# A change to a kernel

A Trainium2 kernel in raw Bass. Each change is traced through the code before it is run; then its result is given, and at the end why.

## The inputs

From the reference program:

~~~python
kernel_name = 'mk_macaron_d1_jaxref_r8_ab15b7'
~~~

The reference program's inputs, by name, type and shape:

~~~text
L0_attn_x: float32 [32, 256, 128]
L0_attn_Wqkv: float32 [384, 128]
L0_attn_bqkv: float32 [384]
L0_attn_Wout: float32 [128, 128]
L0_attn_bout: float32 [128]
L0_attn_proj: float32 [16, 8, 64]
L0_ffn_W1: float32 [128, 512]
L0_ffn_b1: float32 [512]
L0_ffn_W2: float32 [512, 128]
L0_ffn_b2: float32 [128]
L0_ffn_ln_gamma: float32 [128]
L0_ffn_ln_beta: float32 [128]
L0_ffn_Wr: float32 [128, 8]
L0_ffn_br: float32 [8]
~~~

## The kernel

This version passes the check below. Parts that the changes do not touch are left out, as marked.

~~~python
import math
from contextlib import ExitStack
import concourse.bass as bass
from concourse import mybir
F32 = mybir.dt.float32
F16 = mybir.dt.float16
F32R = mybir.dt.float32r
I32 = mybir.dt.int32
ALU = mybir.AluOpType
ACT = mybir.ActivationFunctionType
AX_X = mybir.AxisListType.X
P = 128
EPS = 1e-5
DELTA = 1e-6
LOG2E = math.log2(math.e)
SCALE, SPARSITY = 0.8, 0.1
class Steps:
    def __init__(self, eng, sem, before):
        self.eng, self.sem, self.before, self.n = eng, sem, before, 0
    def __call__(self, ins):
        self.n += 1
        ins.then_inc(self.sem, 1)
        self.eng.wait_ge(self.sem, self.before + self.n)
def macaron_kernel(nc, x_in, Wqkv, bqkv, Wout, bout, proj, W1, b1, W2, b2, gamma, beta, Wr, br, out):
    B, S, C = x_in.shape
    H, D, M = proj.shape
    FF = W1.shape[1]
    E = Wr.shape[1]
    G = B * S // P
    SUB = 4
    T = SUB * P
    NT = G // SUB
    NSEQ = T // S
    FC = FF // P
    K2 = 2 * FC
    PAIRS = H // 2
    COMBOS = NSEQ * H
    HG = 4
    GROUPS = H // HG
    VW = 32
    AW = S + P
    assert C == P and H * D == P and S == 2 * P and 2 * M == P and NSEQ == 2 and FC == 4
    x_dram = x_in.rearrange("b (g p) c -> p (b g) c", p=P)
    out_dram = out.rearrange("b (g p) c -> p (b g) c", p=P)
    with ExitStack() as ctx:
        def sb(name, shape, dt=F32):
            return ctx.enter_context(nc.sbuf_tensor(name, shape, dt))
        def bank(name):
            return ctx.enter_context(nc.psum_tensor(name, [P, 512], F32))
        def sem(name):
            return ctx.enter_context(nc.semaphore(name))
        x = sb("x_all", [P, G, C])
        ident = sb("ident", [P, P])
# ... lines 54 to 58 left out
        wqkv_sb = sb("wqkv_sb", [P, 3, C])
        wout_sb = sb("wout_sb", [P, C])
        bqk_sb = sb("bqk_sb", [P, 2])
        proj_bd = sb("proj_blockdiag", [P, H * M])
        wr_sb = sb("wr_sb", [P, E])
        gamma_sb = sb("gamma_sb", [P, 1])
        beta_sb = sb("beta_sb", [P, 1])
        bv_rows = sb("bv_rows", [P, C])
        bout_rows = sb("bout_rows", [P, C])
        br_rows = sb("br_rows", [P, E])
        wv_t = sb("wv_t", [P, C])
        wout_t = sb("wout_t", [P, C])
        feat_w = sb("feat_w", [P, 2, H * M])
        feat_h = sb("feat_h", [P, 2, H * M], F32R)
        feat_l = sb("feat_l", [P, 2, H * M], F32R)
        w1h = [sb("w1h_clean", [P, FC, P], F32R), sb("w1h_perturbed", [P, FC, P], F32R)]
        w1l = [sb("w1l_clean", [P, FC, P], F32R), sb("w1l_perturbed", [P, FC, P], F32R)]
        feat_b = sb("feat_b", [P, PAIRS, 2])
        wr_g = sb("wr_g", [P, VW])
        beta_wide = sb("beta_wide", [P, P])
        wr_l = sb("wr_l", [P, E])
        logit_b = sb("logit_b", [P, E])
        BITS = 31
# ... lines 82 to 113 left out
        two = sb("two", [P, SUB, E])
# ... lines 115 to 121 left out
        prob = sb("prob", [P, 2, SUB])
        hid = [sb(f"hid{i}", [P, T]) for i in range(4)]
        yT = [sb(f"yT{i}", [P, T]) for i in range(2)]
        qf = [sb(f"qf{i}", [P, T]) for i in range(2)]
        kf = [sb(f"kf{i}", [P, T]) for i in range(2)]
        v_aug = sb("v_aug", [P, SUB, H, VW])
        aw = [sb(f"aw{i}", [P, AW]) for i in range(4)]
# ... lines 129 to 133 left out
        bk = [bank(f"bank{i}") for i in range(8)]
        X_BANK = bk[7]
        CNT_BANK = [bk[4], bk[5]]
        TOT_BANK = [bk[6], bk[7]]
        H_BANK = [bk[0], bk[1], bk[2]]
        Y_BANK = [bk[3], bk[4]]
        YTOK_BANK = bk[5]
        L_BANK = bk[6]
        Q_BANK, KEY_BANK = bk[0], bk[1]
        S_BANK = [bk[2], bk[3], bk[4]]
        C_BANK = bk[5]
        T_BANK = bk[6]
# ... lines 146 to 148 left out
        cols_loaded = sem("cols_loaded")
        x0_loaded = sem("x0_loaded")
        x_loaded = sem("x_loaded")
        proj_zeroed = sem("proj_zeroed")
# ... lines 153 to 156 left out
        setup_copied = sem("setup_copied")
# ... lines 158 to 163 left out
        bits_ready = sem("bits_ready")
        logit_b_psum = sem("logit_b_psum")
        logit_b_copied = sem("logit_b_copied")
        feat_w_psum = sem("feat_w_psum")
        perturb_step = sem("perturb_step")
        weights_ready = sem("weights_ready")
        stats_step = sem("stats_step")
# ... lines 171 to 175 left out
        xnT_ready = sem("xnT_ready")
        xnTh_step = sem("xnTh_step")
        xnT_split = sem("xnT_split")
        feat_w_copied = sem("feat_w_copied")
        w1h_ready = sem("w1h_ready")
        w1h_p_ready = sem("w1h_p_ready")
        clean_ready = sem("clean_ready")
        feat_w_ready = sem("feat_w_ready")
        b_ready = sem("b_ready")
        ratio_step = sem("ratio_step")
        rstd2_ready = sem("rstd2_ready")
# ... lines 187 to 196 left out
        y_ready = sem("y_ready")
        ytok_psum = sem("ytok_psum")
        y_added = sem("y_added")
        feat_psum = sem("feat_psum")
        feat_ready = sem("feat_ready")
        v_psum = sem("v_psum")
        v_ready = sem("v_ready")
# ... lines 204 to 213 left out
        attn_added = sem("attn_added")
        bout_added = sem("bout_added")
        stored = sem("stored")
        N_W, N_COLS, N_B, N_X = 3, 7 + H, FC + 3, 5
        XL = (G - SUB) // N_X
        block = ctx.enter_context(nc.Block())
        @block.sync
        def _(sp):
            sp.dma_start(w1[0][:, :, :], W1.rearrange("h (c f) -> h c f", c=FC)).then_inc(w1_loaded, 16)
            sp.dma_start(w2[0][:, :, :], W2.rearrange("(c f) h -> f c h", c=FC)).then_inc(w2_loaded, 16)
            sp.dma_start(wqkv_sb[:, :, :], Wqkv.rearrange("(a o) c -> o a c", a=3)).then_inc(w_loaded, 16)
            sp.dma_start(wout_sb[:, :], Wout).then_inc(w_loaded, 16)
            sp.dma_start(wr_sb[:, :], Wr).then_inc(w_loaded, 16)
            sp.dma_start(x[:, 0:SUB, :], x_dram[:, 0:SUB, :]).then_inc(x0_loaded, 16)
            sp.wait_ge(proj_zeroed, 1)
            for h in range(H):
                sp.dma_start(proj_bd[h * D:(h + 1) * D, h * M:(h + 1) * M], proj[h]).then_inc(cols_loaded, 16)
            for lo in range(SUB, G, XL):
                sp.dma_start(x[:, lo:lo + XL, :], x_dram[:, lo:lo + XL, :]).then_inc(x_loaded, 16)
            with sp.Fori(0, NT) as i:
                sp.wait_ge(y_added, 2 * (i + NT) + 3)
                sp.dma_start(out_dram[:, bass.ds(i * SUB, SUB), :], x[:, bass.ds(i * SUB, SUB), :]).then_inc(stored, 16)
            sp.wait_ge(stored, 16 * NT)
        @block.scalar
        def _(act):
            column = lambda v: v.rearrange("(f a) -> f a", a=1)
            row = lambda v, n: v.rearrange("(a c) -> a c", a=1).to_broadcast([P, n])
            for c in range(FC):
                act.dma_start(b1c[0][:, c:c + 1], column(b1[c * P:(c + 1) * P])).then_inc(b_loaded, 16)
            act.dma_start(b2c[0][:, :], column(b2)).then_inc(b_loaded, 16)
            act.dma_start(ab1_row[:, :], row(b1, FF)).then_inc(b_loaded, 16)
            act.dma_start(ab2_row[:, :], row(b2, C)).then_inc(b_loaded, 16)
            for a in range(2):
                act.dma_start(bqk_sb[:, a:a + 1], column(bqkv[a * C:(a + 1) * C])).then_inc(cols_loaded, 16)
            act.dma_start(gamma_sb[:, :], column(gamma)).then_inc(cols_loaded, 16)
            act.dma_start(beta_sb[:, :], column(beta)).then_inc(cols_loaded, 16)
            act.dma_start(bv_rows[:, :], row(bqkv[2 * C:3 * C], C)).then_inc(cols_loaded, 16)
            act.dma_start(bout_rows[:, :], row(bout, C)).then_inc(cols_loaded, 16)
            act.dma_start(br_rows[:, :], row(br, E)).then_inc(cols_loaded, 16)
            def xnT_copy(n):
                act.wait_ge(xnT_psum, n + 1)
                nc.scalar.copy(xnT[:, :], X_BANK[:, :]).then_inc(xnT_ready, 1)
            def ffn_body(t, n):
                for k in range(K2):
                    e, c = divmod(k, FC)
                    if k == FC and isinstance(t, int) and t == 0:
                        act.wait_ge(b_ready, 1)
                    if k == 6:
                        xnT_copy(n + 1)
                    act.wait_ge(hid_psum, K2 * t + k + 1)
                    if k >= 4:
                        act.wait_ge(hid_used, K2 * t + k - 3)
                    nc.scalar.activation(hid[k % 4][:, :], H_BANK[k % 3][:, :], ACT.Gelu_apprx_tanh,
                                         bias=b1c[e][:, c:c + 1]).then_inc(hid_ready, 1)
                    if k == 1:
                        act.wait_ge(logT_psum, t + 1)
                        nc.scalar.copy(logT[:, :], L_BANK[:, 0:P]).then_inc(logT_ready, 1)
                    if k == 5:
                        act.wait_ge(hid_used, K2 * t + FC)
                        nc.scalar.activation(yT[0][:, :], Y_BANK[0][:, :], ACT.Identity,
                                             bias=b2c[0][:, 0:1]).then_inc(y_ready, 1)
                act.wait_ge(hid_used, K2 * (t + 1))
                nc.scalar.activation(yT[1][:, :], Y_BANK[1][:, :], ACT.Identity,
                                     bias=b2c[1][:, 0:1]).then_inc(y_ready, 1)
            def features(i, p):
                for a, (src, dst) in enumerate(((Q_BANK, qf), (KEY_BANK, kf))):
                    act.wait_ge(feat_psum, 2 * PAIRS * i + 2 * p + a + 1)
                    if p >= 2 and a == 0:
                        act.wait_ge(score_psum, COMBOS * i + 4 * (p - 1))
                    nc.scalar.activation(dst[p % 2][:, :], src[:, :], ACT.Relu,
                                         bias=feat_b[:, p, a:a + 1]).then_inc(feat_ready, 1)
            def ctx_copy(i, g):
                act.wait_ge(aw_used, COMBOS * i + 8 * (g + 1))
                nc.scalar.copy(ctxT[g % 2][:, :], C_BANK[:, :]).then_inc(ctxT_ready, 1)
            def ctxn_copy(i):
                act.wait_ge(ctxnT_psum, i + 1)
                nc.scalar.copy(ctxnT[:, :], T_BANK[:, :]).then_inc(ctxnT_ready, 1)
            def attn_body(i, n, first):
                for p in range(PAIRS):
                    features(i, p)
                    if p == 2 and not first:
                        ctxn_copy(i - 1)
                    if p >= 3 and p % 2 == 1:
                        ctx_copy(i, (p - 3) // 2)
                xnT_copy(n + 1)
                ctx_copy(i, GROUPS - 1)
            act.wait_ge(b_loaded, 16 * N_B)
            nc.scalar.activation(gelu_warm[:, :], b2c[0][:, :], ACT.Gelu_apprx_tanh)
            with act.Fori(0, BITS) as b:
                for g in range(2):
                    act.wait_ge(cnt_psum, 2 * b + g + 1)
                    nc.scalar.copy(cnt[g][:, :], CNT_BANK[g][:, 0:2]).then_inc(cnt_ready, 1)
            xnT_copy(0)
            act.wait_ge(setup_psum, 1)
            nc.scalar.copy(wv_t[:, :], bk[0][:, 0:P]).then_inc(setup_copied, 1)
            nc.scalar.copy(wout_t[:, :], bk[0][:, P:2 * P]).then_inc(setup_copied, 1)
            nc.scalar.copy(feat_b[:, :, :].rearrange("p a b -> p (a b)"), bk[1][:, 0:2 * PAIRS]).then_inc(setup_copied, 1)
            for a in range(2):
                act.wait_ge(feat_w_psum, a + 1)
                for half in range(2):
                    cols = slice(half * 512, (half + 1) * 512)
                    nc.scalar.copy(feat_h[:, a, cols], bk[2 + half][:, :]).then_inc(feat_w_copied, 1)
                    nc.scalar.copy(feat_w[:, a, cols], bk[2 + half][:, :]).then_inc(feat_w_copied, 1)
            ffn_body(0, 0)
            with act.Fori(1, NT) as i:
                ffn_body(i, i)
            attn_body(0, NT, True)
            with act.Fori(1, NT) as i:
                attn_body(i, i + NT, False)
            ctxn_copy(NT - 1)
            with act.Fori(0, NT) as i:
                ffn_body(i + NT, i + 2 * NT)
        @block.gpsimd
        def _(pool):
            nc.gpsimd.memset(proj_bd[:, :], 0.0).then_inc(proj_zeroed, 1)
            nc.gpsimd.memset(ident[:, :], 0.0).then_inc(const_step, 1)
            nc.gpsimd.memset(causal[:, :], 1.0).then_inc(const_step, 1)
            nc.gpsimd.memset(v_aug[:, :, :, :], 0.0).then_inc(const_step, 1)
            nc.gpsimd.memset(wr_g[:, :], 0.0).then_inc(const_step, 1)
            nc.gpsimd.memset(minus_half[:, :], -0.5).then_inc(const_step, 1)
            nc.gpsimd.memset(eps_tile[:, :], EPS).then_inc(const_step, 1)
            nc.gpsimd.memset(two[:, :, :], 2.0).then_inc(const_step, 1)
            nc.gpsimd.memset(ones16[:, :], 1.0).then_inc(const_step, 1)
            pool.wait_ge(const_step, 8)
            nc.gpsimd.affine_select(out=ident[:, :], in_=ident[:, :], compare_op=ALU.not_equal, fill=1.0,
                                    base=0, pattern=[[-1, P]], channel_multiplier=1).then_inc(const_step, 1)
# ... lines 340 to 351 left out
            def rstd_pow(n):
                pool.wait_ge(stats_ready, n + 1)
                step = Steps(pool, norm_step, 1 * n)
                step(nc.gpsimd.tensor_tensor(var_eps[:, :], mv[:, :, 1], eps_tile[:, :], ALU.add))
                nc.gpsimd.tensor_tensor(rstd[:, :], var_eps[:, :], minus_half[:, :], ALU.pow).then_inc(rstd_ready, 1)
            def ffn_body(t, n):
                pool.wait_ge(rstd_ready, n + 1)
                step = Steps(pool, ratio_step, 3 * t)
                step(nc.gpsimd.tensor_tensor(ratio[:, :], mv[:, :, 1], rstd[:, :], ALU.mult))
                step(nc.gpsimd.tensor_tensor(ratio[:, :], ratio[:, :], rstd[:, :], ALU.mult))
                step(nc.gpsimd.tensor_tensor(ratio[:, :], ratio[:, :], eps_tile[:, :], ALU.add))
                nc.gpsimd.tensor_tensor(rstd2[:, :], ratio[:, :], minus_half[:, :], ALU.pow).then_inc(rstd2_ready, 1)
                rstd_pow(n + 1)
                pool.wait_ge(z_ready, t + 1)
                nc.gpsimd.tensor_tensor(ez[:, :, :], two[:, :, :], z[:, :, :], ALU.pow).then_inc(ez_ready, 1)
            def attn_body(i, n):
                pool.wait_ge(xn_ready, n + 1)
                xt = x[:, bass.ds(i * SUB, SUB), :]
                nc.gpsimd.tensor_tensor(xt, xt, bout_rows[:, :].unsqueeze(1).to_broadcast([P, SUB, C]),
                                        ALU.add).then_inc(bout_added, 1)
                rstd_pow(n + 1)
            rstd_pow(0)
            pool.wait_ge(w1_loaded, 16)
            nc.gpsimd.tensor_copy(w1h[0][:, :, :], w1[0][:, :, :]).then_inc(w1h_ready, 1)
            pool.wait_ge(w1h_ready, 1)
            nc.gpsimd.tensor_tensor(w1l[0][:, :, :], w1[0][:, :, :], w1h[0][:, :, :].bitcast(F32),
                                    ALU.subtract).then_inc(clean_ready, 1)
            for a in range(2):
                pool.wait_ge(feat_w_copied, 4 * (a + 1))
                nc.gpsimd.tensor_tensor(feat_l[:, a, :], feat_w[:, a, :], feat_h[:, a, :].bitcast(F32),
                                        ALU.subtract).then_inc(feat_w_ready, 1)
            pool.wait_ge(cols_loaded, 16 * N_COLS)
            with pool.Fori(0, NT) as i:
                ffn_body(i, i)
            with pool.Fori(0, NT) as i:
                attn_body(i, i + NT)
# ... lines 388 to 390 left out
        def _(dve):
            V = nc.vector
            setup = Steps(dve, setup_step, 0)
            flat = "p c f -> p (c f)"
            def magnitude(dst, src):
                return V.tensor_scalar(dst.bitcast(I32), src.bitcast(I32), 0x7FFFFFFF, None, ALU.bitwise_and)
            def changed(n):
                return max(1, int(n * SPARSITY / 2))
# ... lines 399 to 403 left out
            def compare(g):
                for col in range(2):
                    last = V.tensor_scalar(below[g][:, col, :], mag[g][:, :], trial[g][:, col:col + 1].bitcast(F32),
                                           None, ALU.is_lt)
                last.then_inc(mask_ready, 1)
            def accept(g, b, before):
                dve.wait_ge(tot_ready, before + 1)
                for col, most in enumerate((changed(C * FF) - 1, C * FF - changed(C * FF))):
                    last = V.tensor_scalar(keep[g][:, col:col + 1], TOT_BANK[g][:, col:col + 1], float(most),
                                           bits_f[:, bass.ds(b, 1)], ALU.is_le, ALU.mult)
                return last
            def stats(n, tile):
                for g in range(SUB):
                    V.bn_stats(bn6[:, g, :], x[:, bass.ds(tile * SUB + g, 1), :]).then_inc(stats_step, 1)
                dve.wait_ge(stats_step, SUB * (n + 1))
                V.memset(spare[:, :], 0.0)
                for g in range(SUB):
                    last = V.bn_aggr(mv[:, g, :], bn6[:, g, :])
                last.then_inc(stats_ready, 1)
# ... lines 423 to 442 left out
            def normalise(n, tile):
                dve.wait_ge(rstd_ready, n + 1)
                for g in range(SUB):
                    last = V.tensor_scalar(xn[:, g, :], x[:, bass.ds(tile * SUB + g, 1), :], mv[:, g, 0:1],
                                           rstd[:, g:g + 1], ALU.subtract, ALU.mult)
                last.then_inc(xn_ready, 1)
            def split_xnT(n):
                dve.wait_ge(xnT_ready, n + 1)
                V.tensor_copy(xnTh[:, :], xnT[:, :]).then_inc(xnTh_step, 1)
                dve.wait_ge(xnTh_step, n + 1)
                V.tensor_tensor(xnTl[:, :], xnT[:, :], xnTh[:, :].bitcast(F32), ALU.subtract).then_inc(xnT_split, 1)
            def add_expert(t, e, tile):
                dve.wait_ge(ytok_psum, 2 * t + e + 1)
                for g in range(SUB):
                    xt = x[:, bass.ds(tile * SUB + g, 1), :]
                    last = V.scalar_tensor_tensor(out=xt, in0=YTOK_BANK[:, g * P:(g + 1) * P],
                                                  scalar=prob[:, e, g:g + 1], in1=xt, op0=ALU.mult, op1=ALU.add)
                last.then_inc(y_added, 1)
            def ffn_body(t, n, tile, following, before):
                if before is not None:
                    add_expert(t - 1, 1, before)
                dve.wait_ge(rstd2_ready, t + 1)
                stats(n + 1, following)
                dve.wait_ge(z_psum, t + 1)
                step = Steps(dve, z_step, 3 * t)
                raw = L_BANK[:, P:2 * P].rearrange("p (g w) -> p g w", g=SUB)[:, :, 0:E]
                step(V.tensor_tensor(z[:, :, :], raw, rstd2[:, :].unsqueeze(2).to_broadcast([P, SUB, E]), ALU.mult))
                step(V.tensor_tensor(z[:, :, :], z[:, :, :], logit_b[:, :].unsqueeze(1).to_broadcast([P, SUB, E]), ALU.add))
                step(V.tensor_reduce(zmax[:, :], z[:, :, :], AX_X, ALU.max))
                V.tensor_tensor(z[:, :, :], z[:, :, :], zmax[:, :].unsqueeze(2).to_broadcast([P, SUB, E]),
                                ALU.subtract).then_inc(z_ready, 1)
                dve.wait_ge(xnT_psum, n + 1)
                normalise(n + 1, following)
                dve.wait_ge(ez_ready, t + 1)
                step = Steps(dve, prob_step, 4 * t)
                step(V.tensor_reduce(esum[:, :], ez[:, :, 1:E], AX_X, ALU.add))
                step(V.tensor_tensor(etot[:, :], esum[:, :], ez[:, :, 0], ALU.add))
                step(V.reciprocal(erec[:, :], etot[:, :]))
                V.scalar_tensor_tensor(out=prob[:, 0, :], in0=ez[:, :, 0], scalar=0.5, in1=erec[:, :],
                                       op0=ALU.mult, op1=ALU.mult)
                step(V.scalar_tensor_tensor(out=prob[:, 1, :], in0=esum[:, :], scalar=0.5, in1=erec[:, :],
                                            op0=ALU.mult, op1=ALU.mult))
                dve.wait_ge(hid_psum, K2 * (t + 1))
                split_xnT(n + 1)
                add_expert(t, 0, tile)
            def scores_masked(i, m):
                dve.wait_ge(score_psum, COMBOS * i + m + 1)
                if m >= 4:
                    dve.wait_ge(aw_used, COMBOS * i + m - 3)
                V.tensor_tensor(aw[m % 4][:, :], S_BANK[m % 3][:, 0:AW], causal[:, :], ALU.mult).then_inc(aw_ready, 1)
            def ctx_normalised(i, g):
                dve.wait_ge(ctok_psum, GROUPS * i + g + 1)
                raw = T_BANK[:, :].rearrange("p (s j w) -> p s j w", s=SUB, j=HG)
                step = Steps(dve, norm_ctx_step, 2 * (GROUPS * i + g))
                step(V.tensor_scalar(den[:, :, :], raw[:, :, :, D], DELTA, None, ALU.add))
                step(V.reciprocal(rden[:, :, :], den[:, :, :]))
                part = ctxn[:, :, g * HG * D:(g + 1) * HG * D].rearrange("p s (j d) -> p s j d", j=HG)
                V.tensor_tensor(part, raw[:, :, :, 0:D], rden[:, :, :].unsqueeze(3).to_broadcast([P, SUB, HG, D]),
                                ALU.mult).then_inc(ctxn_ready, 1)
            def attn_finished(i, tile):
                dve.wait_ge(attn_psum, i + 1)
                dve.wait_ge(bout_added, i + 1)
                xt = x[:, bass.ds(tile * SUB, SUB), :]
                V.tensor_tensor(xt, X_BANK[:, :].rearrange("p (s c) -> p s c", s=SUB), xt, ALU.add).then_inc(attn_added, 1)
            def attn_body(i, n, following, before):
                dve.wait_ge(v_psum, i + 1)
                V.tensor_tensor(v_aug[:, :, :, 0:D], X_BANK[:, :].rearrange("p (s h d) -> p s h d", s=SUB, h=H),
                                bv_rows[:, :].rearrange("p (h d) -> p h d", h=H).unsqueeze(1).to_broadcast([P, SUB, H, D]),
                                ALU.add).then_inc(v_ready, 1)
                for m in range(COMBOS):
                    scores_masked(i, m)
                    if m == 1 and before is not None:
                        ctx_normalised(i - 1, GROUPS - 1)
                    if m == 9 and before is not None:
                        attn_finished(i - 1, before)
                    if m >= 13 and m % 8 == 5:
                        ctx_normalised(i, (m - 13) // 8)
                    if m == 11:
                        stats(n + 1, following)
                    if m == 18:
                        dve.wait_ge(xnT_psum, n + 1)
                        normalise(n + 1, following)
                    if m == 28:
                        split_xnT(n + 1)
            normalise(0, 0)
            dve.wait_ge(const_ready, 1)
            dve.wait_ge(w_loaded, 16 * N_W)
            dve.wait_ge(cols_loaded, 16 * N_COLS)
            setup(V.tensor_scalar(wr_g[:, 0:E], wr_sb[:, :], gamma_sb[:, 0:1], LOG2E, ALU.mult, ALU.mult))
            setup(V.tensor_scalar(wr_l[:, :], wr_sb[:, :], LOG2E, None, ALU.mult))
# ... lines 533 to 535 left out
            V.scalar_tensor_tensor(out=logit_b[:, :], in0=br_rows[:, :], scalar=LOG2E, in1=bk[1][:, 64:64 + E],
                                   op0=ALU.mult, op1=ALU.add).then_inc(logit_b_copied, 1)
            step = Steps(dve, perturb_step, 0)
            def perturb(top, bot, clean, pert):
                step(V.scalar_tensor_tensor(out=bot, in0=top, scalar=-2.0, in1=bot, op0=ALU.mult, op1=ALU.add))
                step(V.tensor_scalar(top, clean, SCALE, None, ALU.mult))
                step(V.scalar_tensor_tensor(out=bot, in0=bot, scalar=-1.0, in1=top, op0=ALU.max, op1=ALU.mult))
                step(V.tensor_tensor(pert, clean, bot, ALU.add))
            def perturb_matrix(g, w):
                step(V.tensor_scalar(mask_top[:, :], mag[g][:, :], found[g][:, 1:2].bitcast(F32), None, ALU.is_ge))
                step(V.tensor_scalar(mask_bot[:, :], mag[g][:, :], found[g][:, 0:1].bitcast(F32), None, ALU.is_le))
                perturb(mask_top[:, :], mask_bot[:, :], w[0][:, :, :].rearrange(flat), w[1][:, :, :].rearrange(flat))
# ... lines 548 to 567 left out
            V.memset(spare[:, :], 0.0).then_inc(b_ready, 1)
            dve.wait_ge(x_loaded, 16 * N_X)
            ffn_body(0, 0, 0, 1, None)
            with dve.Fori(1, NT) as i:
                ffn_body(i, i, i, (i + 1) % NT, i - 1)
            add_expert(NT - 1, 1, NT - 1)
            attn_body(0, NT, 1, None)
            with dve.Fori(1, NT) as i:
                attn_body(i, i + NT, (i + 1) % NT, i - 1)
            ctx_normalised(NT - 1, GROUPS - 1)
# ... lines 578 to 583 left out
        def _(pe):
# ... lines 585 to 596 left out
            def xn_transposed(n):
                pe.wait_ge(xn_ready, n + 1)
                for g in range(SUB):
                    last = nc.tensor.transpose(X_BANK[:, g * P:(g + 1) * P], xn[:, g, :], ident[:, :])
                last.then_inc(xnT_psum, 1)
            def mm3(dst, wh, wl):
                mm(dst, wh, xnTh[:, :], start=True, stop=False)
                mm(dst, wh, xnTl[:, :], start=False, stop=False)
                return mm(dst, wl, xnTh[:, :], start=False, stop=True)
            def y_transposed(t, e):
                pe.wait_ge(y_ready, 2 * t + e + 1)
                pe.wait_ge(y_added, 2 * t + e + 1)
                for g in range(SUB):
                    last = nc.tensor.transpose(YTOK_BANK[:, g * P:(g + 1) * P], yT[e][:, g * P:(g + 1) * P],
                                               ident[:, :])
                last.then_inc(ytok_psum, 1)
            def ffn_body(t, n, first):
                def hidden(k):
                    e, c = divmod(k, FC)
                    if k >= 3:
                        pe.wait_ge(hid_ready, K2 * t + k - 2)
                    mm3(H_BANK[k % 3][:, :], w1h[e][:, c, :], w1l[e][:, c, :]).then_inc(hid_psum, 1)
                def output(k):
                    e, c = divmod(k, FC)
                    pe.wait_ge(hid_ready, K2 * t + k + 1)
                    last = mm(Y_BANK[e][:, :], w2[e][:, c, :], hid[k % 4][:, :], start=(c == 0), stop=(c == FC - 1))
                    last.then_inc(hid_used, 1)
                pe.wait_ge(xnT_split, n + 1)
                hidden(0)
                hidden(1)
                for g in range(SUB):
                    last = mm(L_BANK[g * VW:(g + 1) * VW, 0:P], wr_g[:, :], xnT[:, g * P:(g + 1) * P],
                              start=True, stop=True, tile_position=(0, g * VW))
                last.then_inc(logT_psum, 1)
                if not first:
                    y_transposed(t - 1, 1)
                hidden(2)
                output(0)
                pe.wait_ge(logT_ready, t + 1)
                nc.tensor.transpose(L_BANK[:, P:2 * P], logT[:, :], ident[:, :]).then_inc(z_psum, 1)
                for k in range(3, K2):
                    if k == FC and isinstance(t, int) and t == 0:
                        pe.wait_ge(weights_ready, 1)
                    hidden(k)
                    if k == 6 and isinstance(t, int) and t == 0:
                        pe.wait_ge(weights_ready, 2)
                    if k == 5:
                        xn_transposed(n + 1)
                    output(k - 2)
                    if k == 6:
                        y_transposed(t, 0)
                output(6)
                output(7)
            def ctx_transposed(i, g):
                pe.wait_ge(ctxT_ready, GROUPS * i + g + 1)
                if g >= 1:
                    pe.wait_ge(ctxn_ready, GROUPS * i + g)
                for s in range(SUB):
                    last = nc.tensor.transpose(T_BANK[:, s * P:(s + 1) * P], ctxT[g % 2][:, s * P:(s + 1) * P],
                                               ident[:, :])
                last.then_inc(ctok_psum, 1)
            def ctxn_transposed(i):
                pe.wait_ge(ctxn_ready, GROUPS * (i + 1))
                for s in range(SUB):
                    last = nc.tensor.transpose(T_BANK[:, s * P:(s + 1) * P], ctxn[:, s, :], ident[:, :])
                last.then_inc(ctxnT_psum, 1)
            def projected(i):
                pe.wait_ge(ctxnT_ready, i + 1)
                for s in range(SUB):
                    last = mm(X_BANK[:, s * P:(s + 1) * P], ctxnT[:, s * P:(s + 1) * P], wout_t[:, :],
                              start=True, stop=True)
                last.then_inc(attn_psum, 1)
            def attn_body(i, n, first):
                def features(p):
                    if p >= 1:
                        pe.wait_ge(feat_ready, 2 * (PAIRS * i + p))
                    for a, dst in enumerate((Q_BANK, KEY_BANK)):
                        mm3(dst[:, :], feat_h[:, a, p * P:(p + 1) * P],
                            feat_l[:, a, p * P:(p + 1) * P]).then_inc(feat_psum, 1)
                def scores(m):
                    p, b, e = m // 4, m // 2 % 2, m % 2
                    rows = slice(e * M, (e + 1) * M)
                    if m % 4 == 0:
                        pe.wait_ge(feat_ready, 2 * (PAIRS * i + p + 1))
                    if m >= 3:
                        pe.wait_ge(aw_ready, COMBOS * i + m - 2)
                    q, k, o = qf[p % 2], kf[p % 2], S_BANK[m % 3]
                    mm(o[:, 0:S], k[rows, b * S:b * S + P], q[rows, b * S:(b + 1) * S], start=True, stop=True)
                    mm(o[:, S:AW], k[rows, b * S + P:(b + 1) * S], q[rows, b * S + P:(b + 1) * S],
                       start=True, stop=True).then_inc(score_psum, 1)
                def context(m):
                    p, b, e = m // 4, m // 2 % 2, m % 2
                    g, j = divmod(2 * p + e, HG)
                    if m == 0:
                        pe.wait_ge(v_ready, i + 1)
                    if m % 8 == 0 and m > 0:
                        pe.wait_ge(ctxT_ready, GROUPS * i + g)
                    pe.wait_ge(aw_ready, COMBOS * i + m + 1)
                    rows = slice(j * VW, (j + 1) * VW)
                    h = 2 * p + e
                    mm(C_BANK[rows, b * S:(b + 1) * S], v_aug[:, 2 * b, h, :], aw[m % 4][:, 0:S], start=True,
                       stop=False, tile_position=(0, j * VW))
                    last = mm(C_BANK[rows, b * S + P:(b + 1) * S], v_aug[:, 2 * b + 1, h, :], aw[m % 4][:, S:AW],
                              start=False, stop=True, tile_position=(0, j * VW))
                    last.then_inc(aw_used, 1)
                pe.wait_ge(xnT_split, n + 1)
                features(0)
                for s in range(SUB):
                    last = mm(X_BANK[:, s * P:(s + 1) * P], xnT[:, s * P:(s + 1) * P], wv_t[:, :], start=True, stop=True)
                last.then_inc(v_psum, 1)
                for m in range(COMBOS):
                    if m % 4 == 0 and m // 4 + 1 < PAIRS:
                        features(m // 4 + 1)
                    scores(m)
                    if m >= 2:
                        context(m - 2)
                    if not first:
                        if m == 1:
                            ctx_transposed(i - 1, GROUPS - 1)
                        if m == 4:
                            ctxn_transposed(i - 1)
                        if m == 8:
                            pe.wait_ge(v_ready, i + 1)
                            projected(i - 1)
                    if m >= 12 and m % 8 == 4:
                        ctx_transposed(i, (m - 12) // 8)
                    if m == 26:
                        if not first:
                            pe.wait_ge(attn_added, i)
                        xn_transposed(n + 1)
                context(COMBOS - 2)
                context(COMBOS - 1)
            xn_transposed(0)
            pe.wait_ge(w_loaded, 16 * N_W)
            pe.wait_ge(cols_loaded, 16 * N_COLS)
            nc.tensor.transpose(bk[0][:, 0:P], wqkv_sb[:, 2, :], ident[:, :])
            nc.tensor.transpose(bk[0][:, P:2 * P], wout_sb[:, :], ident[:, :])
            for p in range(PAIRS):
                last = mm(bk[1][:, 2 * p:2 * p + 2], proj_bd[:, p * P:(p + 1) * P], bqk_sb[:, :], start=True, stop=True)
            last.then_inc(setup_psum, 1)
            for a in range(2):
                if a == 1:
                    pe.wait_ge(feat_w_copied, 4)
                for half in range(2):
                    last = mm(bk[2 + half][:, :], wqkv_sb[:, a, :], proj_bd[:, half * 512:(half + 1) * 512],
                              start=True, stop=True)
                last.then_inc(feat_w_psum, 1)
            pe.wait_ge(setup_step, 7)
            mm(bk[1][:, 64:64 + E], beta_wide[:, :], wr_l[:, :], start=True, stop=True).then_inc(logit_b_psum, 1)
            pe.wait_ge(clean_ready, 1)
            pe.wait_ge(feat_w_copied, 8)
            pe.wait_ge(logit_b_copied, 1)
            ffn_body(0, 0, True)
            with pe.Fori(1, NT) as i:
                ffn_body(i, i, False)
            y_transposed(NT - 1, 1)
            pe.wait_ge(y_added, 2 * NT + 1)
            pe.wait_ge(setup_copied, 3)
            pe.wait_ge(feat_w_ready, 2)
            attn_body(0, NT, True)
            with pe.Fori(1, NT) as i:
                attn_body(i, i + NT, False)
            ctx_transposed(NT - 1, GROUPS - 1)
# ... lines 760 to 766 left out
_INS = ["L0_attn_x", "L0_attn_Wqkv", "L0_attn_bqkv", "L0_attn_Wout", "L0_attn_bout", "L0_attn_proj", "L0_ffn_W1",
        "L0_ffn_b1", "L0_ffn_W2", "L0_ffn_b2", "L0_ffn_ln_gamma", "L0_ffn_ln_beta", "L0_ffn_Wr", "L0_ffn_br"]
def kernel(**inputs):
# ... lines 770 to 774 left out
    for name in _INS:
        a = np.ascontiguousarray(inputs[name])
        arrays["in_" + name] = a
        args.append(nc.dram_tensor("in_" + name, a.shape, mybir.dt.from_np(a.dtype), kind="ExternalInput").ap())
    shape = arrays["in_L0_attn_x"].shape
    out = nc.dram_tensor("out_x", shape, F32, kind="ExternalOutput").ap()
# ... lines 781 to 784 left out
~~~

## The check

Each version is built for the chip and then run in the instruction-level simulator with its race detector on. The run must end, and the outputs must be finite and agree with the reference within bounds. A version can fail by a data race, a semaphore race, a deadlock, NaN or inf, wrong values, a read of memory that it has not written, or a refusal by the build. The simulator fills memory that was never written with NaN and refuses most reads of bytes that still belong to an earlier tile.

## Change 1, to the kernel above

~~~diff
--- before.py
+++ after.py
@@ -37,6 +37,7 @@
     COMBOS = NSEQ * H
     HG = 4
     GROUPS = H // HG
+    COPIES = P // (HG * D)
     VW = 32
     AW = S + P
     assert C == P and H * D == P and S == 2 * P and 2 * M == P and NSEQ == 2 and FC == 4
@@ -59,7 +60,7 @@
         wqkv_sb = sb("wqkv_sb", [P, 3, C])
         wout_sb = sb("wout_sb", [P, C])
         bqk_sb = sb("bqk_sb", [P, 2])
-        proj_bd = sb("proj_blockdiag", [P, H * M])
+        proj_copies = sb("proj_copies", [P, H * M])
         wr_sb = sb("wr_sb", [P, E])
         gamma_sb = sb("gamma_sb", [P, 1])
         beta_sb = sb("beta_sb", [P, 1])
@@ -68,12 +69,12 @@
         br_rows = sb("br_rows", [P, E])
         wv_t = sb("wv_t", [P, C])
         wout_t = sb("wout_t", [P, C])
-        feat_w = sb("feat_w", [P, 2, H * M])
-        feat_h = sb("feat_h", [P, 2, H * M], F32R)
-        feat_l = sb("feat_l", [P, 2, H * M], F32R)
+        wqk_t = sb("wqk_t", [P, 2, C])
+        wqk_h = sb("wqk_h", [P, 2, C], F32R)
+        wqk_l = sb("wqk_l", [P, 2, C], F32R)
+        proj_parts = sb("proj_parts", [P, H * M], F32R)
         w1h = [sb("w1h_clean", [P, FC, P], F32R), sb("w1h_perturbed", [P, FC, P], F32R)]
         w1l = [sb("w1l_clean", [P, FC, P], F32R), sb("w1l_perturbed", [P, FC, P], F32R)]
-        feat_b = sb("feat_b", [P, PAIRS, 2])
         wr_g = sb("wr_g", [P, VW])
         beta_wide = sb("beta_wide", [P, P])
         wr_l = sb("wr_l", [P, E])
@@ -122,6 +123,8 @@
         prob = sb("prob", [P, 2, SUB])
         hid = [sb(f"hid{i}", [P, T]) for i in range(4)]
         yT = [sb(f"yT{i}", [P, T]) for i in range(2)]
+        qk_part = [sb("qk_high", [P, 2, T], F32R), sb("qk_low", [P, 2, T], F32R)]
+        qk_stack = sb("qk_stack", [P, 2, GROUPS, T], F32R)
         qf = [sb(f"qf{i}", [P, T]) for i in range(2)]
         kf = [sb(f"kf{i}", [P, T]) for i in range(2)]
         v_aug = sb("v_aug", [P, SUB, H, VW])
@@ -164,7 +167,6 @@
         bits_ready = sem("bits_ready")
         logit_b_psum = sem("logit_b_psum")
         logit_b_copied = sem("logit_b_copied")
-        feat_w_psum = sem("feat_w_psum")
         perturb_step = sem("perturb_step")
         weights_ready = sem("weights_ready")
         stats_step = sem("stats_step")
@@ -176,10 +178,10 @@
         xnT_ready = sem("xnT_ready")
         xnTh_step = sem("xnTh_step")
         xnT_split = sem("xnT_split")
-        feat_w_copied = sem("feat_w_copied")
         w1h_ready = sem("w1h_ready")
         w1h_p_ready = sem("w1h_p_ready")
         clean_ready = sem("clean_ready")
+        proj_rounded = sem("proj_rounded")
         feat_w_ready = sem("feat_w_ready")
         b_ready = sem("b_ready")
         ratio_step = sem("ratio_step")
@@ -197,6 +199,10 @@
         y_ready = sem("y_ready")
         ytok_psum = sem("ytok_psum")
         y_added = sem("y_added")
+        qk_psum = sem("qk_psum")
+        qk_high_ready = sem("qk_high_ready")
+        qk_low_ready = sem("qk_low_ready")
+        stacked = [sem(f"stacked{g}") for g in range(GROUPS)]
         feat_psum = sem("feat_psum")
         feat_ready = sem("feat_ready")
         v_psum = sem("v_psum")
@@ -214,7 +220,7 @@
         attn_added = sem("attn_added")
         bout_added = sem("bout_added")
         stored = sem("stored")
-        N_W, N_COLS, N_B, N_X = 3, 7 + H, FC + 3, 5
+        N_W, N_COLS, N_B, N_X = 3, 7 + COPIES * HG, FC + 3, 5
         XL = (G - SUB) // N_X
         block = ctx.enter_context(nc.Block())
         @block.sync
@@ -226,10 +232,24 @@
             sp.dma_start(wr_sb[:, :], Wr).then_inc(w_loaded, 16)
             sp.dma_start(x[:, 0:SUB, :], x_dram[:, 0:SUB, :]).then_inc(x0_loaded, 16)
             sp.wait_ge(proj_zeroed, 1)
-            for h in range(H):
-                sp.dma_start(proj_bd[h * D:(h + 1) * D, h * M:(h + 1) * M], proj[h]).then_inc(cols_loaded, 16)
+            for c in range(COPIES):
+                for j in range(HG):
+                    lo = c * HG * D + j * D
+                    sp.dma_start(proj_copies[lo:lo + D, :].rearrange("d (g j m) -> d g j m", j=HG, m=M)[:, :, j, :],
+                                 proj.rearrange("(g j) d m -> d g j m", j=HG)[:, :, j, :]).then_inc(cols_loaded, 16)
             for lo in range(SUB, G, XL):
                 sp.dma_start(x[:, lo:lo + XL, :], x_dram[:, lo:lo + XL, :]).then_inc(x_loaded, 16)
+            def stack(i, first):
+                sp.wait_ge(qk_low_ready, 2 * (i + 1))
+                for g in range(GROUPS):
+                    if not first:
+                        sp.wait_ge(feat_psum, 2 * PAIRS * (i - 1) + 4 * (g + 1))
+                    for c in range(COPIES):
+                        sp.dma_start(qk_stack[c * HG * D:(c + 1) * HG * D, :, g, :].bitcast(F32),
+                                     qk_part[c % 2][g * HG * D:(g + 1) * HG * D, :, :].bitcast(F32)).then_inc(stacked[g], 16)
+            stack(0, True)
+            with sp.Fori(1, NT) as i:
+                stack(i, False)
             with sp.Fori(0, NT) as i:
                 sp.wait_ge(y_added, 2 * (i + NT) + 3)
                 sp.dma_start(out_dram[:, bass.ds(i * SUB, SUB), :], x[:, bass.ds(i * SUB, SUB), :]).then_inc(stored, 16)
@@ -280,8 +300,14 @@
                     act.wait_ge(feat_psum, 2 * PAIRS * i + 2 * p + a + 1)
                     if p >= 2 and a == 0:
                         act.wait_ge(score_psum, COMBOS * i + 4 * (p - 1))
-                    nc.scalar.activation(dst[p % 2][:, :], src[:, :], ACT.Relu,
-                                         bias=feat_b[:, p, a:a + 1]).then_inc(feat_ready, 1)
+                    nc.scalar.activation(dst[p % 2][:, :], src[:, :], ACT.Relu).then_inc(feat_ready, 1)
+            def qk_high(i, a):
+                act.wait_ge(qk_psum, 2 * i + a + 1)
+                if not (isinstance(i, int) and i == 0):
+                    for g in range(GROUPS):
+                        act.wait_ge(stacked[g], 16 * COPIES * i)
+                nc.scalar.activation(qk_part[0][:, a, :], X_BANK[:, :], ACT.Identity,
+                                     bias=bqk_sb[:, a:a + 1]).then_inc(qk_high_ready, 1)
             def ctx_copy(i, g):
                 act.wait_ge(aw_used, COMBOS * i + 8 * (g + 1))
                 nc.scalar.copy(ctxT[g % 2][:, :], C_BANK[:, :]).then_inc(ctxT_ready, 1)
@@ -295,7 +321,10 @@
                         ctxn_copy(i - 1)
                     if p >= 3 and p % 2 == 1:
                         ctx_copy(i, (p - 3) // 2)
-                xnT_copy(n + 1)
+                    if p == 4:
+                        xnT_copy(n + 1)
+                    if p in (5, 6):
+                        qk_high(i + 1, p - 5)
                 ctx_copy(i, GROUPS - 1)
             act.wait_ge(b_loaded, 16 * N_B)
             nc.scalar.activation(gelu_warm[:, :], b2c[0][:, :], ACT.Gelu_apprx_tanh)
@@ -307,16 +336,15 @@
             act.wait_ge(setup_psum, 1)
             nc.scalar.copy(wv_t[:, :], bk[0][:, 0:P]).then_inc(setup_copied, 1)
             nc.scalar.copy(wout_t[:, :], bk[0][:, P:2 * P]).then_inc(setup_copied, 1)
-            nc.scalar.copy(feat_b[:, :, :].rearrange("p a b -> p (a b)"), bk[1][:, 0:2 * PAIRS]).then_inc(setup_copied, 1)
-            for a in range(2):
-                act.wait_ge(feat_w_psum, a + 1)
-                for half in range(2):
-                    cols = slice(half * 512, (half + 1) * 512)
-                    nc.scalar.copy(feat_h[:, a, cols], bk[2 + half][:, :]).then_inc(feat_w_copied, 1)
-                    nc.scalar.copy(feat_w[:, a, cols], bk[2 + half][:, :]).then_inc(feat_w_copied, 1)
+            qk_cols = bk[0][:, 2 * P:4 * P].rearrange("p (a o) -> p a o", a=2)
+            nc.scalar.copy(wqk_h[:, :, :], qk_cols).then_inc(setup_copied, 1)
+            nc.scalar.copy(wqk_t[:, :, :], qk_cols).then_inc(setup_copied, 1)
             ffn_body(0, 0)
             with act.Fori(1, NT) as i:
                 ffn_body(i, i)
+            act.wait_ge(cols_loaded, 16 * N_COLS)
+            qk_high(0, 0)
+            qk_high(0, 1)
             attn_body(0, NT, True)
             with act.Fori(1, NT) as i:
                 attn_body(i, i + NT, False)
@@ -325,7 +353,7 @@
                 ffn_body(i + NT, i + 2 * NT)
         @block.gpsimd
         def _(pool):
-            nc.gpsimd.memset(proj_bd[:, :], 0.0).then_inc(proj_zeroed, 1)
+            nc.gpsimd.memset(proj_copies[:, :], 0.0).then_inc(proj_zeroed, 1)
             nc.gpsimd.memset(ident[:, :], 0.0).then_inc(const_step, 1)
             nc.gpsimd.memset(causal[:, :], 1.0).then_inc(const_step, 1)
             nc.gpsimd.memset(v_aug[:, :, :, :], 0.0).then_inc(const_step, 1)
@@ -376,11 +404,16 @@
             pool.wait_ge(w1h_ready, 1)
             nc.gpsimd.tensor_tensor(w1l[0][:, :, :], w1[0][:, :, :], w1h[0][:, :, :].bitcast(F32),
                                     ALU.subtract).then_inc(clean_ready, 1)
-            for a in range(2):
-                pool.wait_ge(feat_w_copied, 4 * (a + 1))
-                nc.gpsimd.tensor_tensor(feat_l[:, a, :], feat_w[:, a, :], feat_h[:, a, :].bitcast(F32),
-                                        ALU.subtract).then_inc(feat_w_ready, 1)
             pool.wait_ge(cols_loaded, 16 * N_COLS)
+            nc.gpsimd.tensor_copy(proj_parts[:, :], proj_copies[:, :]).then_inc(proj_rounded, 1)
+            pool.wait_ge(proj_rounded, 1)
+            low = slice(P // 2, P)
+            nc.gpsimd.tensor_tensor(proj_parts[low, :], proj_copies[low, :], proj_parts[low, :].bitcast(F32),
+                                    ALU.subtract).then_inc(feat_w_ready, 1)
+            pool.wait_ge(feat_w_ready, 1)
+            pool.wait_ge(setup_copied, 4)
+            nc.gpsimd.tensor_tensor(wqk_l[:, :, :], wqk_t[:, :, :], wqk_h[:, :, :].bitcast(F32),
+                                    ALU.subtract).then_inc(feat_w_ready, 1)
             with pool.Fori(0, NT) as i:
                 ffn_body(i, i)
             with pool.Fori(0, NT) as i:
@@ -504,6 +537,11 @@
                 dve.wait_ge(bout_added, i + 1)
                 xt = x[:, bass.ds(tile * SUB, SUB), :]
                 V.tensor_tensor(xt, X_BANK[:, :].rearrange("p (s c) -> p s c", s=SUB), xt, ALU.add).then_inc(attn_added, 1)
+            def qk_low(i, a):
+                dve.wait_ge(qk_high_ready, 2 * i + a + 1)
+                V.scalar_tensor_tensor(out=qk_part[1][:, a, :], in0=X_BANK[:, :], scalar=bqk_sb[:, a:a + 1],
+                                       in1=qk_part[0][:, a, :].bitcast(F32), op0=ALU.add,
+                                       op1=ALU.subtract).then_inc(qk_low_ready, 1)
             def attn_body(i, n, following, before):
                 dve.wait_ge(v_psum, i + 1)
                 V.tensor_tensor(v_aug[:, :, :, 0:D], X_BANK[:, :].rearrange("p (s h d) -> p s h d", s=SUB, h=H),
@@ -517,13 +555,15 @@
                         attn_finished(i - 1, before)
                     if m >= 13 and m % 8 == 5:
                         ctx_normalised(i, (m - 13) // 8)
+                    if m == 4:
+                        stats(n + 1, following)
                     if m == 11:
-                        stats(n + 1, following)
-                    if m == 18:
                         dve.wait_ge(xnT_psum, n + 1)
                         normalise(n + 1, following)
-                    if m == 28:
+                    if m == 16:
                         split_xnT(n + 1)
+                    if m in (20, 24):
+                        qk_low(i + 1, m // 4 - 5)
             normalise(0, 0)
             dve.wait_ge(const_ready, 1)
             dve.wait_ge(w_loaded, 16 * N_W)
@@ -571,6 +611,8 @@
             with dve.Fori(1, NT) as i:
                 ffn_body(i, i, i, (i + 1) % NT, i - 1)
             add_expert(NT - 1, 1, NT - 1)
+            qk_low(0, 0)
+            qk_low(0, 1)
             attn_body(0, NT, 1, None)
             with dve.Fori(1, NT) as i:
                 attn_body(i, i + NT, (i + 1) % NT, i - 1)
@@ -666,13 +708,19 @@
                     last = mm(X_BANK[:, s * P:(s + 1) * P], ctxnT[:, s * P:(s + 1) * P], wout_t[:, :],
                               start=True, stop=True)
                 last.then_inc(attn_psum, 1)
+            def qk_projected(i, a):
+                if a == 1:
+                    pe.wait_ge(qk_low_ready, 2 * i + 1)
+                mm3(X_BANK[:, :], wqk_h[:, a, :], wqk_l[:, a, :]).then_inc(qk_psum, 1)
             def attn_body(i, n, first):
                 def features(p):
+                    if p % 2 == 0:
+                        pe.wait_ge(stacked[p // 2], 16 * COPIES * (i + 1))
                     if p >= 1:
                         pe.wait_ge(feat_ready, 2 * (PAIRS * i + p))
                     for a, dst in enumerate((Q_BANK, KEY_BANK)):
-                        mm3(dst[:, :], feat_h[:, a, p * P:(p + 1) * P],
-                            feat_l[:, a, p * P:(p + 1) * P]).then_inc(feat_psum, 1)
+                        mm(dst[:, :], proj_parts[:, p * P:(p + 1) * P], qk_stack[:, a, p // 2, :], start=True,
+                           stop=True).then_inc(feat_psum, 1)
                 def scores(m):
                     p, b, e = m // 4, m // 2 % 2, m % 2
                     rows = slice(e * M, (e + 1) * M)
@@ -699,8 +747,8 @@
                     last = mm(C_BANK[rows, b * S + P:(b + 1) * S], v_aug[:, 2 * b + 1, h, :], aw[m % 4][:, S:AW],
                               start=False, stop=True, tile_position=(0, j * VW))
                     last.then_inc(aw_used, 1)
-                pe.wait_ge(xnT_split, n + 1)
                 features(0)
+                pe.wait_ge(qk_low_ready, 2 * (i + 1))
                 for s in range(SUB):
                     last = mm(X_BANK[:, s * P:(s + 1) * P], xnT[:, s * P:(s + 1) * P], wv_t[:, :], start=True, stop=True)
                 last.then_inc(v_psum, 1)
@@ -720,10 +768,17 @@
                             projected(i - 1)
                     if m >= 12 and m % 8 == 4:
                         ctx_transposed(i, (m - 12) // 8)
-                    if m == 26:
-                        if not first:
+                    if m == 12:
+                        if first:
+                            pe.wait_ge(v_ready, 1)
+                        else:
                             pe.wait_ge(attn_added, i)
                         xn_transposed(n + 1)
+                    if m == 18:
+                        pe.wait_ge(xnT_split, n + 2)
+                        qk_projected(i + 1, 0)
+                    if m == 22:
+                        qk_projected(i + 1, 1)
                 context(COMBOS - 2)
                 context(COMBOS - 1)
             xn_transposed(0)
@@ -731,28 +786,23 @@
             pe.wait_ge(cols_loaded, 16 * N_COLS)
             nc.tensor.transpose(bk[0][:, 0:P], wqkv_sb[:, 2, :], ident[:, :])
             nc.tensor.transpose(bk[0][:, P:2 * P], wout_sb[:, :], ident[:, :])
-            for p in range(PAIRS):
-                last = mm(bk[1][:, 2 * p:2 * p + 2], proj_bd[:, p * P:(p + 1) * P], bqk_sb[:, :], start=True, stop=True)
+            for a in range(2):
+                last = nc.tensor.transpose(bk[0][:, (2 + a) * P:(3 + a) * P], wqkv_sb[:, a, :], ident[:, :])
             last.then_inc(setup_psum, 1)
-            for a in range(2):
-                if a == 1:
-                    pe.wait_ge(feat_w_copied, 4)
-                for half in range(2):
-                    last = mm(bk[2 + half][:, :], wqkv_sb[:, a, :], proj_bd[:, half * 512:(half + 1) * 512],
-                              start=True, stop=True)
-                last.then_inc(feat_w_psum, 1)
             pe.wait_ge(setup_step, 7)
             mm(bk[1][:, 64:64 + E], beta_wide[:, :], wr_l[:, :], start=True, stop=True).then_inc(logit_b_psum, 1)
             pe.wait_ge(clean_ready, 1)
-            pe.wait_ge(feat_w_copied, 8)
+            pe.wait_ge(setup_copied, 4)
             pe.wait_ge(logit_b_copied, 1)
             ffn_body(0, 0, True)
             with pe.Fori(1, NT) as i:
                 ffn_body(i, i, False)
             y_transposed(NT - 1, 1)
             pe.wait_ge(y_added, 2 * NT + 1)
-            pe.wait_ge(setup_copied, 3)
             pe.wait_ge(feat_w_ready, 2)
+            pe.wait_ge(xnT_split, NT + 1)
+            qk_projected(0, 0)
+            qk_projected(0, 1)
             attn_body(0, NT, True)
             with pe.Fori(1, NT) as i:
                 attn_body(i, i + NT, False)
~~~

### Trace

1. Hunks in order.
- Adds `COPIES = P // (HG * D)`.
- `proj_bd` becomes `proj_copies`; `feat_w/h/l` and `feat_b` give way to `wqk_t/h/l` and `proj_parts` (F32R).
- New `qk_part[0..1]` [P,2,T] and `qk_stack` [P,2,GROUPS,T].
- Semaphores: two removed; `proj_rounded`, `qk_psum`, `qk_high_ready`, `qk_low_ready`, `stacked[g]` added. `N_COLS = 7 + COPIES*HG`.
- SP: new proj loads, and `stack` (SBUF to SBUF DMAs).
- ACT: Relu without bias, `qk_high`, `xnT_copy` moved to p == 4, setup copies from bk[0].
- Pool: rounding of `proj_parts`, low half, `wqk_l`.
- DVE: `qk_low`; stats, normalise, split moved to m = 4, 11, 16.
- PE: `qk_projected`, a single matmul in `features`, `xn_transposed` at m == 12, setup transposes.

2. Shapes. The asserts give M = 64 and H*D = 128. The removed code loops `for half in range(2)` over 512 columns of H*M, so H*M = 1024, H = 16, D = 8. Then PAIRS = 8, COMBOS = 32 (matching `m == 28` and `ctx_copy` with g up to 3), GROUPS = 4, HG*D = 32, COPIES = 4, N_COLS = 23. SP issues 16 proj DMAs and ACT 7: 23 increments of 16, consistent. `qk_stack` is 2*4*512*4 = 16 KiB per partition, `qk_part` 8 KiB, while 24 KiB of `feat_*` leave; net growth is small.

3. Arithmetic of the features. `proj_copies` rows c*32+j*8.. hold `proj[g*4+j]` in columns (g,j,m), zero elsewhere from the memset. `proj_parts` rows 0-63 hold the high part, rows 64-127 the low part. `qk_stack` block c holds `qk_part[c % 2]` rows g*32..: high, low, high, low. The contraction gives Ph·qh + Ph·ql + Pl·qh + Pl·ql. Pair p covers columns p*128.. = heads 2p, 2p+1, whose group is 2p // 4 = p // 2, the index used in `qk_stack[:, a, p // 2, :]`. `wqkv_sb[o, a, c]` transposed gives [c, o], so `mm3` yields q[o, t], and the bias `bqk_sb[:, a]` is per o. The old path computed W^T·proj and bias·proj, the same function. Values agree.

4. Semaphore index versus `stacked`: PE waits `stacked[p // 2]` at p = 0, 2, 4, 6, so g = 0..3, for 64*(i+1); each `stack` adds 4*16 per g. `stack(i)` overwrites group g after `feat_psum >= 16(i-1) + 4(g+1)`, the last read of group g in tile i-1 (p = 2g+1, a = 1). Can DMAs of tile i+1 fill a count meant for tile i? They need `qk_low_ready >= 2(i+2)`, behind `qk_high(i+1)`, which waits every `stacked[g] >= 64(i+1)`. One batch per semaphore is in flight.

5. The last trip. `attn_body(NT-1)` calls `qk_high(NT, ·)`, waiting `stacked >= 64*NT`, which `stack(0..NT-1)` supplies. `qk_projected(NT, ·)` waits `xnT_split >= 2NT+1`, given by `split_xnT(2NT)` at m == 16. No stack is needed for tile NT. The last attention trip itself ends.

6. X_BANK inside an attention trip. V matmul, read by DVE (`v_ready`); `projected` at m == 8 waits `v_ready`; `xn_transposed` at m == 12 waits `attn_added >= i` (or `v_ready` first); `xnT_copy` reads it; `qk_projected(i+1,0)` waits `xnT_split >= n+2`, which follows `xnT_ready`; `qk_low` waits `qk_high_ready`, so ACT and DVE reads are serial; a == 1 waits `qk_low_ready >= 2i+1`; the next V matmul waits `qk_low_ready >= 2(i+1)`. Each handover is closed.

7. `xnT` overwrite. `xnT_copy(n+1)` follows `xn_transposed(n+1)`, later on PE than the V matmul of tile n; the Trainium skill, TensorE page, states matmuls complete in program order. `xnTh` is rewritten by `split_xnT(n+1)` after `xnT_ready`, hence after `qk_projected(i,1)` of the prior trip. Safe.

8. Is there a cycle in the new schedule? PE issues features(p) at m = 4(p-1). ACT `xnT_copy` comes after features(4) (PE m = 12) and `ctx_copy(i,0)` (aw_used 8, context(7) at PE m = 9). PE `xn_transposed` at m = 12 needs DVE normalise at m = 11, which needs scores(11), done, and `rstd_ready`. Pool: `attn_body(i)` waits `xn_ready n+1`, then `rstd_pow(n+1)` waits stats at DVE m = 4. Fine. PE m = 16 features(5) needs `feat_ready` of p = 4. PE m = 18 waits split at DVE m = 16, needing scores(16) and `xnT_ready`: available. ACT p = 5: features(5), `ctx_copy(i,1)` needs context(15) at PE m = 17, then `qk_high` needs PE m = 18. DVE m = 20 `qk_low` follows scores_masked(20); PE m = 20 `ctx_transposed(i,1)` needs `ctxT_ready`, given. PE m = 22: scores(22) needs aw_ready 20, context(20) needs 21, then `qk_low_ready`: given. ACT p = 6 `qk_high(·,1)` needs PE m = 22; scores(24) needs feat_ready of p = 6, earlier. No cycle.

9. Moved `stats` at m == 4 writes `mv` and reads `x[following]`. The `mv` readers: normalise(n) earlier on DVE with `xn_ready`, Pool `rstd_pow(n)` done before it. Does `x[following]` have a late writer? For i = NT-1, following = 0, finished at i = 1. With i = NT-1 and `before` = NT-2 the tiles differ provided NT > 2; N_X = 5 dividing G-SUB gives 4(NT-1) % 5 = 0, so NT ≥ 6. `rstd` rewrite by Pool follows `xn_ready n+1`. `xn` rewrite waits `xnT_psum n+1`. Closed.

10. Exit from attention into the second FFN pass. The last trip leaves X_BANK holding k of `qk_projected(NT,1)`, read by ACT `qk_high(NT,1)` and DVE `qk_low(NT,1)` at m == 24. The next X_BANK writer is `projected(NT-1)` in the PE tail, lines 760-766 left out. `projected` waits `ctxnT_ready`, from ACT `ctxn_copy(NT-1)`, which follows `ctxnT_psum`, which follows `ctxn_ready >= 4*NT` from DVE after its m = 24 `qk_low`. DVE is a FIFO queue, and intermediate `aw_ready` increments on later instructions carry the order. Closed by that chain.

11. Entry into attention. `qk_projected(0,0)` waits `xnT_split >= NT+1`, after `xnT_copy(NT)`; `feat_w_ready >= 2` covers `proj_parts` and `wqk_l`. `wqk_h` is covered by `setup_copied >= 4`. bk[0] is rewritten by `hidden(0)` only after that same wait. `qk_low(0,·)` reads `bqk_sb`, after DVE's `cols_loaded` wait. Q_BANK reuse at features(0) of tile i: `stacked` follows `qk_low_ready`, from ACT's p = 6 only; KEY/Q reads of p = 7 precede? scores(28) waits `feat_ready` for p = 7, earlier on PE. Closed.

12. Pool same-engine order: `proj_rounded` and `feat_w_ready >= 1` waits separate the writes; the low-half operands all start at partition 64. `qk_part[0]` rewrite: `qk_high(i+1)` waits `stacked`, which follows `qk_low(i)`; `qk_low(i+1)` follows `qk_high_ready`. `qk_low` has one PSUM tensor input, and its SBUF input and scalar start at partition 0.

13. Legality. The DMA views are bitcast to F32 on both sides, so no cast, which the Trainium skill, DMA page, reserves to GpSimd. Whether the build accepts an F32R matmul operand last written by an F32-view DMA, the Trainium skill does not say. The proj DMA steps partitions in dim 0 only.

14. Weighing. No race, cycle or value fault was found. The riskiest new access is the `stack` DMA into `qk_stack`, closed by `sp.wait_ge(feat_psum, ...)` and `pe.wait_ge(stacked[p // 2], ...)`; the residual doubt is a build refusal over F32R provenance. The forecast is a pass.

Verdict before the run: it passes the check (chance of passing: 66 in 100).

### Result

The version passed the check.

## Why change 1 passed

A near version failed with a data race:

~~~text
RaceCondition: Serialization hazard (Pool instruction with Q7 core 0 reading SBUF partitions 64-79 then Pool instruction with Q7 core 4 reading SBUF partitions 64-79): the earlier instruction is Pool instruction #88 and engine Pool is only synchronized with Pool instructions through #87 when the current instruction issues; two Q7 cores both reading, or both writing, the same 16 SBUF partitions at the same time can corrupt data and hang the Pool engine (seen on trn2 hardware). Make the Pool engine wait for the earlier instruction's completion before it issues the current one.
Earlier instruction:
[cut]
~~~

From that version to this one:

~~~diff
--- before.py
+++ after.py
@@ -411,4 +411,5 @@
             nc.gpsimd.tensor_tensor(proj_parts[low, :], proj_copies[low, :], proj_parts[low, :].bitcast(F32),
                                     ALU.subtract).then_inc(feat_w_ready, 1)
+            pool.wait_ge(feat_w_ready, 1)
             pool.wait_ge(setup_copied, 4)
             nc.gpsimd.tensor_tensor(wqk_l[:, :, :], wqk_t[:, :, :], wqk_h[:, :, :].bitcast(F32),
~~~

The tightest place is the pair of new Pool subtractions in setup. The first works on `proj_parts[low, :]` with `low = slice(P // 2, P)`, so its operands start at partition 64. Q7 cores are counted from an operand's start partition, so core 0 reads partitions 64-79. The next Pool instruction writes `wqk_l` from `wqk_t` and `wqk_h`, which start at partition 0, so core 4 reads 64-79. The two share no tensor.

The message states the deciding rule: two Q7 cores reading, or writing, the same 16 partitions at once can corrupt data and hang Pool on trn2. The Trainium skill's GPSIMD page adds that consecutive Pool instructions are no barrier between the cores.

`pool.wait_ge(feat_w_ready, 1)` closes it: the first increment of `feat_w_ready` is the low-half instruction's completion. The following `pool.wait_ge(setup_copied, 4)` counts ACT copies and says nothing about the low-half instruction.

Without that line, the near version issued the later instruction synchronized only through #87, while #88 had core 0 reading 64-79. #88 matches the low-half subtraction, the only printed Pool instruction whose operands start at partition 64, and the later one matches the `wqk_l` subtraction; the printed part of the message names no tensors. On the other side, `pool.wait_ge(proj_rounded, 1)` separates the full-width copy from the low-half instruction. The passing version on a chip: not run.

The trace in hindsight. Step 12 named the deciding wait and the start at partition 64, but read the wait as separating writes. The two subtractions share no tensor; the hazard is Q7 cores 0 and 4 reading partitions 64-79 together. Step 14 ranked the `stack` DMA riskiest.

Step 9 holds. It left out Pool's `ffn_body` as a reader of `mv[:, :, 1]`, but that read comes before `rstd_pow(NT)` on Pool, and DVE's wait on `rstd2_ready` ahead of `stats(NT)` already closes it.

Step 10 rested on the left-out PE tail. The result settles step 13's doubt: the build accepted `qk_stack` as an F32R operand after F32-view DMAs.

To carry over. When a change adds a Pool compute instruction whose operands start at a different partition than those of the neighbouring Pool instruction, check for a wait on the earlier one's completion semaphore between them, even when they share no tensor.
